# A change to a kernel

A Trainium2 kernel in raw Bass for eight cores. Each change is traced through the code before it is run; then its result is given, and at the end why.

## The inputs

From the reference program:

~~~python
kernel_name = 'mk_seq_postln_d1_jaxref_4096_abcd1f'
def setup_inputs(seed: int = 0):
    np.random.seed(seed)
    _w = jnp.asarray
    def _L0_attn_setup():
        import jax, jax.numpy as jnp
        import numpy as np
        B, T, D = (1, 2048, 4096)
        H, G = (32, 8)
        HD = D // H
        REP = H // G
        KV_DIM = 2 * HD * G
        key = jax.random.key(seed)
        k0, k1, k2, k3 = jax.random.split(key, 4)
        x = jax.random.normal(k0, (B, T, D), dtype=jnp.float32)
        Wq = jax.random.normal(k1, (D, D), dtype=jnp.float32) * 0.02
        Wkv = jax.random.normal(k2, (D, KV_DIM), dtype=jnp.float32) * 0.02
        Wo = jax.random.normal(k3, (D, D), dtype=jnp.float32) * 0.02
        bo = jnp.zeros((D,), dtype=jnp.float32)
        return {'x': x, 'Wq': Wq, 'Wkv': Wkv, 'Wo': Wo, 'bo': bo}
    _L0_attn_in = _L0_attn_setup()
    def _L0_ffn_setup():
        import jax, jax.numpy as jnp
        import numpy as np
        B_, S, D_IN, D_OUT = (4, 2048, 4096, 4096)
        N, RANK, ALPHA = (8, 16, 32)
        SCALE = ALPHA / RANK
        key = jax.random.key(seed)
        kx, ka, kb, kw, kbias = jax.random.split(key, 5)
        x = jax.random.normal(kx, (B_, S, D_IN), dtype=jnp.float32)
        lora_A = jax.random.normal(ka, (N, RANK, D_IN), dtype=jnp.float32) * (1.0 / np.sqrt(D_IN))
        lora_B = jax.random.normal(kb, (N, D_OUT, RANK), dtype=jnp.float32) * (1.0 / np.sqrt(RANK))
        W = jax.random.normal(kw, (D_OUT, D_IN), dtype=jnp.float32) * (1.0 / np.sqrt(D_IN))
        bias = jax.random.normal(kbias, (D_OUT,), dtype=jnp.float32) * 0.01
        lora_weights = jnp.full((N,), 1.0 / N, dtype=jnp.float32)
        return {'x': x, 'lora_A': lora_A, 'lora_B': lora_B, 'W': W, 'bias': bias, 'lora_weights': lora_weights}
    _L0_ffn_in = _L0_ffn_setup()
    _d = {
        "L0_attn_x": _L0_attn_in["x"],
        "L0_attn_Wq": _L0_attn_in["Wq"],
        "L0_attn_Wkv": _L0_attn_in["Wkv"],
        "L0_attn_Wo": _L0_attn_in["Wo"],
        "L0_attn_bo": _L0_attn_in["bo"],
        "L0_ffn_lora_A": _L0_ffn_in["lora_A"],
        "L0_ffn_lora_B": _L0_ffn_in["lora_B"],
        "L0_ffn_W": _L0_ffn_in["W"],
        "L0_ffn_bias": _L0_ffn_in["bias"],
        "L0_ffn_lora_weights": _L0_ffn_in["lora_weights"],
    }
    _x0 = _d["L0_attn_x"]
    _d["L0_attn_x"] = jax.random.normal(jax.random.fold_in(jax.random.key(seed), 1), (4, 2048, 4096), dtype=_x0.dtype)
    del _x0
    return _d
~~~

## The kernel

This version passes the check below. Parts that the changes do not touch are left out, as marked.

~~~python
import numpy as np
from contextlib import ExitStack
import concourse.bass as bass
import concourse.mybir as mybir
from concourse.bass_utils import run_bass_kernel_spmd
F32 = mybir.dt.float32
BF16 = mybir.dt.bfloat16
U8 = mybir.dt.uint8
AF = mybir.ActivationFunctionType
ALU = mybir.AluOpType
D = 4096
DC = 32
B = 4
T = 2048
TOK = 1024
H = 32
QTS = 8
NXT = 32
XW = 256
NB = 8
FW = 512
SM_SCALE = 1.0 / float(np.sqrt(128.0))
# ... lines 23 to 65 stand in the diff
    d_xo = nc.dram_tensor("xo", [QTS, NB, 128, FW], F32, kind="ExternalInput").ap()
    d_wq = nc.dram_tensor("wq", [H, 128, DC, 128], F32, kind="ExternalInput").ap()
    d_wo = nc.dram_tensor("wo", [NB, 128, DC, FW], F32, kind="ExternalInput").ap()
    d_wt = nc.dram_tensor("wt", [NB, 128, DC, FW], F32, kind="ExternalInput").ap()
    d_wkv = nc.dram_tensor("wkv", [128, DC, 512], F32, kind="ExternalInput").ap()
    d_lat = nc.dram_tensor("lat", [128, DC, 128], F32, kind="ExternalInput").ap()
    d_lbt = nc.dram_tensor("lbt", [128, D], F32, kind="ExternalInput").ap()
    d_lw = nc.dram_tensor("lw", [128, 1], F32, kind="ExternalInput").ap()
    d_bo = nc.dram_tensor("bo", [NB, FW], F32, kind="ExternalInput").ap()
# ... lines 75 to 82 stand in the diff
    def vf32(off, cols):
        return arena[:, off:off + 4 * cols].bitcast(F32)
    kv = vbf(OFF_KV, 32768).rearrange("p (g t w c) -> p g t w c", g=2, t=4, w=2)
    wkv = vbf(OFF_WKV, DC * 512)
    xt = [vbf(o, DC * XW) for o in OFF_XT]
    xm = vbf(OFF_XM, 4 * DC * XW).rearrange("p (s k c) -> p s k c", s=4, k=DC)
    wq = [vbf(OFF_WQ + 8192 * s, DC * 128) for s in range(2)]
    s_big = [vf32(o, 2048) for o in OFF_S_BIG]
    s_small = vf32(OFF_S_SMALL, 1024)
    p_big = [vbf(o, 2048) for o in OFF_P_BIG]
    p_small = [vbf(o, 1024) for o in OFF_P_SMALL]
    pt_big = [vbf(OFF_PT_BIG[0], 16 * 256), vbf(OFF_PT_BIG[1], 14 * 256)]
# ... lines 95 to 114 stand in the diff
    lw = small[:, 385:386]
    mv = small[:, 386:402].rearrange("p (i s) -> p i s", i=QTS)
    sd = small[:, 402:410]
    rstd = small[:, 410:418]
    nmr = small[:, 418:426]
    mx = small[:, 426:434]
# ... lines 121 to 137 stand in the diff
            return P[(i % 2) * 2 + a // 2][:, (a % 2) * 512:(a % 2) * 512 + 256]
        def s_ps(n):
# ... lines 140 to 145 stand in the diff
            return 7 - d % 4, d % 4
        def pieces(d):
            sb, ss = step_tiles(d)
            big, sml = (2 * sb + 2) * 128, (2 * ss + 2) * 128
            return [(0, sb, 0, 1024, 1), (0, ss, 0, sml, 0), (0, sb, 1024, big - 1024, 1),
                    (1, sb, 0, 1024, 3), (1, ss, 0, sml, 2), (1, sb, 1024, big - 1024, 3)]
# ... lines 152 to 156 left out
        def wq_piece(g, h, c):
            dst = wq[h % 2].rearrange("p (k w) -> p k w", k=DC)
            g.dma_start(out=dst[:, 4 * c:4 * c + 4, :],
                        in_=d_wq[h][:, 4 * c:4 * c + 4, :]).then_inc(S["wq%d" % (h % 2)], 16)
        def pool_program(g):
            for c in range(4):
                g.dma_start(out=wkv.rearrange("p (k w) -> p k w", k=DC)[:, 8 * c:8 * c + 8, :],
                            in_=d_wkv[:, 8 * c:8 * c + 8, :]).then_inc(S["wkv%d" % c], 16)
                g.dma_start(out=xt[x_slot(0)].rearrange("p (k w) -> p k w", k=DC)[:, 8 * c:8 * c + 8, :],
                            in_=d_xs[0][:, 8 * c:8 * c + 8, :]).then_inc(S["x0p%d" % c], 16)
            for i in range(1, NXT):
                if i >= 6:
                    g.wait_ge(S["t_kv"], 4 * (i - 6) + 4)
                g.dma_start(out=xt[x_slot(i)].rearrange("p (k w) -> p k w", k=DC),
# ... lines 171 to 173 left out
                        wq_piece(g, i - 26, c)
            g.wait_ge(S["t_kv"], 4 * NXT)
            g.dma_start(out=mask, in_=d_mask).then_inc(S["mask"], 16)
            for h in range(2, H):
                g.wait_ge(S["t_q"], 2 * (h - 2) + 2)
                for c in range(8):
# ... lines 180 to 208 stand in the diff
                if i == 0:
                    for c in range(4):
                        t.wait_ge(S["wkv%d" % c], 16)
                        t.wait_ge(S["x0p%d" % c], 16)
                        for a in range(4):
                            for kc in range(8 * c, 8 * c + 8):
                                if a < 2:
                                    mm = t.matmul(kv_acc(i, a), wkv[:, kc * 512 + a * 128:kc * 512 + a * 128 + 128],
                                                  x[:, kc * XW:(kc + 1) * XW], start=(kc == 0), stop=(kc == DC - 1))
                                else:
                                    mm = t.matmul(kv_acc(i, a), x[:, kc * XW + (a - 2) * 128:kc * XW + (a - 1) * 128],
                                                  wkv[:, kc * 512 + 256:kc * 512 + 512], start=(kc == 0), stop=(kc == DC - 1))
                            if c == 3:
                                mm.then_inc(S["t_kv"], 1)
                    continue
                t.wait_ge(S["x%d" % x_slot(i)], 16 * (x_turn(i) + (0 if x_slot(i) == x_slot(0) else 1)))
                for a in range(4):
                    if i >= 2 and a < 2:
                        t.wait_ge(S["a_kv"], 2 * (i - 2) + a + 1)
                    if i >= 2 and a >= 2:
                        t.wait_ge(S["v_kv"], 2 * (i - 2) + a - 1)
                    for kc in range(DC):
                        if a < 2:
                            mm = t.matmul(kv_acc(i, a), wkv[:, kc * 512 + a * 128:kc * 512 + a * 128 + 128],
                                          x[:, kc * XW:(kc + 1) * XW], start=(kc == 0), stop=(kc == DC - 1))
                        else:
                            mm = t.matmul(kv_acc(i, a), x[:, kc * XW + (a - 2) * 128:kc * XW + (a - 1) * 128],
                                          wkv[:, kc * 512 + 256:kc * 512 + 512], start=(kc == 0), stop=(kc == DC - 1))
                    mm.then_inc(S["t_kv"], 1)
            def q_products():
                for n in range(64):
                    h, hf = q_task(n)
                    t.wait_ge(S["wq%d" % (h % 2)], 128 * (h // 2 + 1))
                    if n < 2:
                        t.wait_ge(S["a_kv"], 2 * NXT)
                        t.wait_ge(S["v_kv"], 2 * NXT)
                    else:
                        t.wait_ge(S["a_q"], n - 1)
                    out = q_ps(n).rearrange("p (s c) -> p s c", s=2)
                    for kc in range(DC):
                        mm = t.matmul(out, wq[h % 2][:, kc * 128:(kc + 1) * 128], xm[:, 2 * hf:2 * hf + 2, kc, :],
                                      start=(kc == 0), stop=(kc == DC - 1))
# ... lines 251 to 286 stand in the diff
            def pv(d, small_one):
                p = d // 4
                g = p // 2
                sb, ss = step_tiles(d)
                if small_one:
                    tile, out, pt = ss, PV_SMALL, pt_small[d % 2]
                    t.wait_ge(S["tr0"], 16 * (d + 1))
                    t.wait_ge(S["tr2"], 16 * (d + 1))
                    if d >= 1:
                        t.wait_ge(S["a_ctx"], 2 * (d - 1) + 2)
                else:
# ... lines 298 to 300 left out
                    if d >= 1:
                        t.wait_ge(S["a_ctx"], 2 * (d - 1) + 1)
                for kc in range(2 * tile + 2):
                    mm = t.matmul(out, kv[:, g // 4, g % 4, 1, kc * 128:(kc + 1) * 128], pt[:, kc * 256:(kc + 1) * 256],
                                  start=(kc == 0), stop=(kc == 2 * tile + 1))
                mm.then_inc(S["t_pv"], 1)
            def scores(d, c):
                hh, tile, k0, nk, _ = pieces(d)[c]
# ... lines 309 to 311 left out
                if n < 2:
                    t.wait_ge(S["a_kv"], 2 * NXT)
                    t.wait_ge(S["v_kv"], 2 * NXT)
                else:
                    t.wait_ge(S["v_s"], n - 1)
                if d % 4 == 0 and c == 0:
                    t.wait_ge(S["a_q"], 4 * p + 4)
                for w0 in range(0, nk, 512):
                    w1 = min(nk, w0 + 512)
                    masked = c % 3 != 0 and w1 == nk
                    mm = t.matmul(s_ps(n)[:, w0:w1], qb[p % 2][hh][:, tile * 128:(tile + 1) * 128],
                                  kv[:, g // 4, g % 4, 0, k0 + w0:k0 + w1], start=True, stop=not masked)
                if c % 3 != 0:
                    if n == 1:
                        t.wait_ge(S["mask"], 16)
                    mm = t.matmul(s_ps(n)[:, nk - 256:nk], mask[:, 256:384], mask[:, 0:256], start=False, stop=True)
# ... lines 328 to 364 stand in the diff
                for a in range(2):
                    sc.wait_ge(S["t_kv"], 4 * i + a + 1)
                    dst = kv[:, a, t, 0, :].rearrange("p (k c) -> p k c", k=16)[:, 4 * jj + e:4 * jj + e + 3:2, :]
                    sc.copy(dst, kv_acc(i, a).rearrange("p (u c) -> p u c", u=2)).then_inc(S["a_kv"], 1)
            def q_out(n):
                h, hf = q_task(n)
                p = h // 2
                sc.wait_ge(S["t_q"], n + 1)
                if n % 4 == 0 and p >= 2:
                    sc.wait_ge(S["t_s"], 24 * (p - 1))
                sc.copy(qb[p % 2][h % 2][:, hf * 512:hf * 512 + 512], q_ps(n)).then_inc(S["a_q"], 1)
            def ctx_out(d, small_one):
                p = d // 4
# ... lines 378 to 386 stand in the diff
                hh = cls // 2
                last_piece = (1, 2, 4, 5)[cls]
                n = (2 * ss + 2) * 128 if cls % 2 == 0 else (2 * sb + 2) * 128
                src = s_small if cls % 2 == 0 else s_big[hh]
                dst = p_small[hh] if cls % 2 == 0 else p_big[hh]
                col = (d % 2) * 4 + cls
                sc.wait_ge(S["v_s"], 6 * d + last_piece + 1)
                if d >= 1:
                    sc.wait_ge(S["tr%d" % cls], 16 * d)
                sc.activation(dst[:, 0:n], src[:, 0:n], AF.Exp, bias=mx[:, col:col + 1], scale=-1.0,
                              accum_out=ls[:, col:col + 1]).then_inc(S["a_exp"], 1)
# ... lines 398 to 404 left out
                    ctx_out(d - 2, True)
                exp_row(d, 1)
                exp_row(d, 2)
                exp_row(d, 3)
                if d < 60:
                    q_out(4 + d)
# ... lines 411 to 433 stand in the diff
                t, e, jj = TILE_ORDER[i]
                for u in range(2):
                    kc = 2 * (2 * jj + u) + e
                    v.wait_ge(S["t_kv"], 4 * i + 2 + u + 1)
                    v.tensor_copy(kv[:, :, t, 1, kc * 128:(kc + 1) * 128],
                                  kv_acc(i, 2 + u).rearrange("p (g c) -> p g c", g=2)).then_inc(S["v_kv"], 1)
            def shifted(d, c):
                hh, tile, k0, nk, cls = pieces(d)[c]
                n = 6 * d + c
                col = (d % 2) * 4 + cls
                v.wait_ge(S["t_s"], n + 1)
                if cls == 0 and d >= 1:
                    v.wait_ge(S["a_exp"], 4 * (d - 1) + 3)
                if cls == 2:
                    v.wait_ge(S["a_exp"], 4 * d + 1)
                if cls % 2 == 1 and k0 == 0 and d >= 1:
                    v.wait_ge(S["a_exp"], 4 * (d - 1) + cls + 1)
                if cls % 2 == 1 and k0 == 0:
                    v.tensor_scalar(s_big[hh][:, 0:1024], s_ps(n)[:, 0:1024], -SM_SCALE, None, ALU.mult, ALU.min,
                                    accum_out=mx1[:, cls:cls + 1]).then_inc(S["v_s"], 1)
                elif cls % 2 == 1:
                    v.wait_ge(S["v_s"], n - 1)
                    v.tensor_scalar(s_big[hh][:, 1024:1024 + nk], s_ps(n)[:, 0:nk], -SM_SCALE, mx1[:, cls:cls + 1],
                                    ALU.mult, ALU.min, accum_out=mx[:, col:col + 1]).then_inc(S["v_s"], 1)
                else:
                    v.tensor_scalar(s_small[:, 0:nk], s_ps(n)[:, 0:nk], -SM_SCALE, None, ALU.mult, ALU.min,
                                    accum_out=mx[:, col:col + 1]).then_inc(S["v_s"], 1)
            def inverse(d, cls):
                col = (d % 2) * 4 + cls
                v.wait_ge(S["a_exp"], 4 * d + cls + 1)
                v.reciprocal(li[:, col:col + 1], ls[:, col:col + 1]).then_inc(S["v_l"], 1)
            def normed(d, cls):
# ... lines 466 to 469 left out
                col = (d % 2) * 4 + cls
                v.wait_ge(S["v_l"], 4 * d + cls + 1)
                v.tensor_scalar_mul(p[:, 0:n], p[:, 0:n], li[:, col:col + 1]).then_inc(S["v_p"], 1)
            for d in range(64):
# ... lines 474 to 478 left out
                    normed(d - 1, 2)
                    inverse(d - 1, 3)
                shifted(d, 2)
                if d >= 1:
                    normed(d - 1, 3)
# ... lines 484 to 561 stand in the diff
                sb, ss = step_tiles(d)
                hh = cls // 2
                tile = ss if cls % 2 == 0 else sb
                nk = 2 * tile + 2
                src = p_small[hh] if cls % 2 == 0 else p_big[hh]
                dst = pt_small[d % 2] if cls % 2 == 0 else pt_big[d % 2]
                sy.wait_ge(S["v_p"], 4 * d + cls + 1)
                if d >= 2:
# ... lines 570 to 646 stand in the diff
                pool_program(g)
            @block.sync
            def _(sy):
                sp_program(sy)
            @block.tensor
# ... lines 652 to 657 left out
            def _(sc):
                act_program(sc)
    return nc
def _stage_inputs(L0_attn_x, L0_attn_Wq, L0_attn_Wkv, L0_attn_Wo, L0_attn_bo,
# ... lines 662 to 673 left out
    lw = np.asarray(L0_ffn_lora_weights, f32)
    wt = np.ascontiguousarray(W.T.reshape(DC, 128, NB, FW).transpose(2, 1, 0, 3))
    lat = np.ascontiguousarray(lA.reshape(128, D).T.reshape(DC, 128, 128).transpose(1, 0, 2))
    lbt = np.ascontiguousarray(lB.transpose(0, 2, 1).reshape(128, D))
# ... lines 678 to 685 left out
    for c in range(8):
# ... lines 687 to 704 left out
        mask = np.zeros((128, 384), f32)
# ... lines 706 to 724 left out
~~~

## The check

Each version is built for the chip and then run in the instruction-level simulator with its race detector on. The run must end, and the outputs must be finite and agree with the reference within bounds. A version can fail by a data race, a semaphore race, a deadlock, NaN or inf, wrong values, a read of memory that it has not written, or a refusal by the build. The simulator fills memory that was never written with NaN and refuses most reads of bytes that still belong to an earlier tile.

## Change 1, to the kernel above

~~~diff
--- before.py
+++ after.py
@@ -23,43 +23,49 @@
 EPS = 1e-5
 MASK_NEG = -1.0e30
 LORA_SCALE = 2.0
-SCRATCH = 4096
-ARENA_BYTES = 223232
-OFF_KV = 0
-OFF_XM = 65536
-OFF_WQ = 131072
-OFF_CTX0 = 147456
+SCRATCH = 2048
+ARENA_BYTES = 225280
+OFF_CTX = 0
+OFF_KV = 8192
+OFF_XM = 73728
+OFF_WQ = 139264
 OFF_S_BIG = (155648, 163840)
 OFF_S_SMALL = 172032
 OFF_P_BIG = (176128, 180224)
 OFF_P_SMALL = (184320, 186368)
 OFF_PT_BIG = (188416, 196608)
 OFF_PT_SMALL = (203776, 206848)
-OFF_MASK = 210944
-OFF_SMALL = 212992
-OFF_Q = (215040, 219136)
-OFF_WKV = 147456
-OFF_XT = (65536, 81920, 98304, 114688, 180224, 196608)
-OFF_WB = (65536, 98304)
-OFF_XCH = (131072, 133120, 135168, 137216)
-OFF_BBC = (139264, 141312)
-OFF_RST = (143360, 145408)
-OFF_ROW = (155648, 172032)
-OFF_YROW = (188416, 196608)
-OFF_LBT32 = 155648
-OFF_HB = 204800
-OFF_LAT = 57344
-OFF_LBTB = 215040
+OFF_Q = (212992, 217088)
+OFF_MASK = 221184
+OFF_SMALL = 223232
+OFF_WKV = 155648
+OFF_XT = (73728, 90112, 106496, 122880, 188416, 204800)
+OFF_ROW = (73728, 90112, 106496, 122880, 139264, 155648, 172032, 188416)
+OFF_RING = (65536, 67584, 69632, 71680, 204800, 206848, 208896, 210944, 212992, 215040)
+NR = 10
+NE = 8
+OFF_HB = 217088
+OFF_BBC = 219136
+OFF_LBT = 221952
 _CACHED = {}
 TILE_ORDER = ([(t, e, jj) for t in range(3) for e in range(2) for jj in range(4)]
               + [(3, 1, jj) for jj in range(4)] + [(3, 0, jj) for jj in range(4)])
-FIRST_TILES = (7, 0, 6, 1, 5, 2, 4, 3)
+TILES = (7, 0, 6, 1, 5, 2, 4, 3)
 def x_slot(i):
     return (i + 2) % 6
 def x_turn(i):
     return sum(1 for k in range(i) if x_slot(k) == x_slot(i))
-def task_tile(n):
-    return FIRST_TILES[n] if n < 8 else n % 8
+def begin(gb, j):
+    if gb < 7:
+        return 33 * gb + j
+    if gb == 7:
+        return 33 * gb + 2 * j
+    if gb == 8:
+        return 2 * j
+    return 41 + 34 * (gb - 9) + (j if gb < 15 else 2 * j)
+LAT0 = 2 * DC * NB // 4
+WT0 = LAT0 + 4
+UNITS = WT0 + LAT0
 def build_nc():
     nc = bass.Bass("TRN2", target_bir_lowering=False, dynamic_dma_scratch_size=SCRATCH)
     d_xs = nc.dram_tensor("xs", [NXT, 128, DC, XW], F32, kind="ExternalInput").ap()
@@ -75,8 +81,6 @@
     d_bi = nc.dram_tensor("bi", [NB, FW], F32, kind="ExternalInput").ap()
     d_mask = nc.dram_tensor("mask", [128, 384], F32, kind="ExternalInput").ap()
     d_out = nc.dram_tensor("out", [QTS, 128, D], F32, kind="ExternalOutput").ap()
-    d_r1 = nc.dram_tensor("r1sc", [QTS, NB, 128, FW], F32, kind="Internal").ap()
-    d_r2 = nc.dram_tensor("r2sc", [QTS, NB, 128, FW], F32, kind="Internal").ap()
     arena = nc.alloc_sbuf_tensor("arena", [128, ARENA_BYTES], U8).ap()
     def vbf(off, cols):
         return arena[:, off:off + 2 * cols].bitcast(BF16)
@@ -95,20 +99,13 @@
     pt_small = [vbf(OFF_PT_SMALL[0], 6 * 256), vbf(OFF_PT_SMALL[1], 8 * 256)]
     mask = vbf(OFF_MASK, 384)
     qb = [[vbf(OFF_Q[s] + 2048 * i, TOK) for i in range(2)] for s in range(2)]
-    ctx0 = vbf(OFF_CTX0, 4 * TOK).rearrange("p (k c) -> p k c", k=4)
-    ctxr = vbf(OFF_KV, 28 * TOK).rearrange("p (k c) -> p k c", k=28)
-    def ctx(k):
-        return ctx0[:, k, :] if k < 4 else ctxr[:, k - 4, :]
-    wb = [vbf(o, DC * FW) for o in OFF_WB]
-    xch = [vf32(o, FW) for o in OFF_XCH]
-    bbc = [vf32(o, FW) for o in OFF_BBC]
-    rst = [vf32(o, FW) for o in OFF_RST]
+    ctx = vbf(OFF_CTX, 32 * TOK).rearrange("p (k c) -> p k c", k=32)
     row = [vf32(o, D) for o in OFF_ROW]
-    yrow = [vbf(o, D) for o in OFF_YROW]
-    lbt32 = vf32(OFF_LBT32, D)
+    early = [vbf(OFF_ROW[1] + 2048 * u, 1024) for u in range(NE)]
+    ring = [vbf(o, 1024) for o in OFF_RING]
     hb = vbf(OFF_HB, TOK)
-    lat = vbf(OFF_LAT, DC * 128)
-    lbtb = vbf(OFF_LBTB, D)
+    bbc = vf32(OFF_BBC, FW)
+    lbt = vbf(OFF_LBT, FW)
     small = vf32(OFF_SMALL, 512)
     bn = small[:, 0:384].rearrange("p (i b s) -> p i b s", i=QTS, b=NB)
     eps = small[:, 384:385]
@@ -121,17 +118,17 @@
     mx1 = small[:, 434:438]
     ls = small[:, 438:446]
     li = small[:, 446:454]
+    lws = small[:, 454:455]
     with ExitStack() as es:
         P = [es.enter_context(nc.psum_tensor(f"P{i}", [128, 1024], F32))[:] for i in range(4)]
         names = (
             [f"x{i}" for i in range(6)] + [f"x0p{i}" for i in range(4)] + [f"wkv{i}" for i in range(4)]
-            + ["wq0", "wq1", "mask", "ini", "lat", "lbt", "bbc0", "bbc1"]
-            + [f"tr{i}" for i in range(4)]
-            + [f"wb{s}{i}" for s in range(2) for i in range(8)]
-            + [f"xch{i}" for i in range(4)] + ["rst0", "rst1", "row0", "row1", "r1c0", "r1c1", "yt0", "yt1", "out0", "out1"]
-            + ["t_kv", "t_q", "t_s", "t_pv", "t_g", "t_h",
-               "a_kv", "a_q", "a_exp", "a_ctx", "a_h", "a_sd", "a_y",
-               "v_ini", "v_kv", "v_s", "v_l", "v_p", "v_xb", "v_r", "v_bn", "v_mv", "v_rs", "v_nm", "v_y", "v_lb"]
+            + ["wq0", "wq1", "mask", "ini", "lbt", "bbc", "out"]
+            + [f"tr{i}" for i in range(4)] + [f"we{i}" for i in range(NE)] + [f"wr{i}" for i in range(NR)]
+            + [f"xr{i}" for i in range(QTS)]
+            + ["t_kv", "t_q", "t_s", "t_pv", "t_g", "t_w", "t_t", "t_h",
+               "a_kv", "a_q", "a_exp", "a_ctx", "a_h", "a_sd", "a_y", "a_t",
+               "v_ini", "v_kv", "v_s", "v_l", "v_p", "v_n", "v_x", "v_r", "v_bn", "v_mv", "v_rs", "v_nm", "v_y", "v_t"]
         )
         S = {n: es.enter_context(nc.semaphore(n)) for n in names}
         def kv_acc(i, a):
@@ -140,6 +137,8 @@
             return P[n % 2]
         def q_ps(n):
             return P[2][:, (n % 2) * 512:(n % 2) * 512 + 512]
+        bank = [P[i][:, 512 * u:512 * u + 512] for i in (2, 0, 1, 3) for u in range(2)]
+        SECOND = (4, 5, 6, 7, 5, 4, 7, 6)
         PV_BIG = P[3][:, 0:256]
         PV_SMALL = P[3][:, 512:768]
         def step_tiles(d):
@@ -180,29 +179,43 @@
                     if h >= 4:
                         g.wait_ge(S["t_s"], 6 * (2 * h - 6) + c)
                     wq_piece(g, h, c)
-            for b in range(2 * NB):
-                src = d_wo[b] if b < NB else d_wt[b - NB]
-                dst = wb[b % 2].rearrange("p (k w) -> p k w", k=DC)
-                if b == 0:
-                    g.wait_ge(S["t_q"], 62)
-                elif b == 1:
-                    g.wait_ge(S["t_q"], 64)
+            g.wait_ge(S["t_q"], 62)
+            for u in range(NE):
+                g.wait_ge(S["t_s"], 6 * 58 + u)
+                for k in range(2):
+                    g.dma_start(out=early[u][:, 512 * k:512 * k + 512],
+                                in_=d_wo[0][:, 2 * u + k, :]).then_inc(S["we%d" % u], 16)
+            g.wait_ge(S["t_pv"], 128)
+            for u in range(NE, UNITS):
+                if u >= NE + NR:
+                    unit_free(g, u - NR)
+                dst = ring[(u - NE) % NR]
+                if u < LAT0:
+                    src = d_wo[u // 16][:, 2 * (u % 16):2 * (u % 16) + 2, :]
+                elif u < WT0:
+                    src = d_lat[:, 8 * (u - LAT0):8 * (u - LAT0) + 8, :]
                 else:
-                    g.wait_ge(S["t_g"], 8 * (b - 1))
-                for c in range(8):
-                    if b == 0:
-                        g.wait_ge(S["t_s"], 6 * 58 + c)
-                        for kc in range(4 * c, 4 * c + 4):
-                            g.dma_start(out=dst[:, kc, :], in_=src[:, kc, :]).then_inc(S["wb0%d" % c], 16)
-                        continue
-                    if b == 1 and c == 0:
-                        for cls in range(4):
-                            g.wait_ge(S["tr%d" % cls], 16 * 64)
-                    g.dma_start(out=dst[:, 4 * c:4 * c + 4, :],
-                                in_=src[:, 4 * c:4 * c + 4, :]).then_inc(S["wb%d%d" % (b % 2, c)], 16)
-                if b == 2:
-                    g.wait_ge(S["t_pv"], 128)
-                    g.dma_start(out=lat.rearrange("p (k w) -> p k w", k=DC), in_=d_lat).then_inc(S["lat"], 16)
+                    b, c = (u - WT0) // 16, (u - WT0) % 16
+                    src = d_wt[b][:, 2 * c:2 * c + 2, :]
+                    if c == 12:
+                        if b >= 1:
+                            g.wait_ge(S["t_g"], 8 * (NB + b))
+                        g.dma_start(out=lbt, in_=d_lbt[:, b * FW:(b + 1) * FW]).then_inc(S["lbt"], 16)
+                g.dma_start(out=dst.rearrange("p (k w) -> p k w", k=src.shape[1]),
+                            in_=src).then_inc(S["wr%d" % ((u - NE) % NR)], 16)
+        def unit_free(g, u):
+            if u >= WT0:
+                g.wait_ge(S["t_w"], 15 * NB + u - WT0 + 1)
+            elif u >= LAT0:
+                g.wait_ge(S["t_h"], 2)
+            elif u % 16 == 15:
+                g.wait_ge(S["t_g"], 8 * (u // 16) + 8)
+            else:
+                g.wait_ge(S["t_w"], 15 * (u // 16) + u % 16 + 1)
+        def unit_of(gb, kc):
+            return 16 * gb + kc // 2 if gb < NB else WT0 + 16 * (gb - NB) + kc // 2
+        def unit_at(u):
+            return early[u] if u < NE else ring[(u - NE) % NR]
         def pe_program(t):
             for i in range(NXT):
                 x = xt[x_slot(i)]
@@ -251,36 +264,88 @@
                         if kc == DC - 1:
                             mm.then_inc(S["t_q"], 1)
                         yield
-            def g_products(n, k0, k1):
-                b, i = n // 8, task_tile(n)
-                out = q_ps(n)
-                if k0 == 0:
-                    if n < 2:
+            def unit_here(u):
+                if u < NE:
+                    t.wait_ge(S["we%d" % u], 32)
+                else:
+                    t.wait_ge(S["wr%d" % ((u - NE) % NR)], 16 * ((u - NE) // NR + 1))
+            def wide(gb, j, kc):
+                i = TILES[j]
+                if kc == 0:
+                    if gb == 0 and j < 2:
                         t.wait_ge(S["a_q"], 64)
+                    elif gb == 0 and j < 6:
+                        t.wait_ge(S["v_s"], 384)
+                    elif gb == 0:
+                        t.wait_ge(S["a_ctx"], 128)
+                    elif gb == NB:
+                        t.wait_ge(S["v_t"], 2 * j + 2)
+                        t.wait_ge(S["a_t"], (2, 4, 6, 8, 12, 12, 16, 16)[j])
+                        if j == 5:
+                            t.wait_ge(S["a_h"], 2)
                     else:
-                        t.wait_ge(S["v_r"], n - 1)
-                for kc in range(k0, k1):
-                    if n % 8 == 0 and kc % 4 == 0:
-                        t.wait_ge(S["wb%d%d" % (b % 2, kc // 4)], 16 * (b // 2 + 1) + (0 if b % 2 else 48))
-                    if n < 8 and kc == 30:
-                        t.wait_ge(S["a_ctx"], 2 * (60 + min(i, 7 - i)) + (1 if i >= 4 else 2))
-                    if b == NB and kc == 0:
-                        t.wait_ge(S["yt%d" % (i % 2)], 32 * (i // 2 + 1))
-                    last = kc == DC - 1 and b < NB
-                    mm = t.matmul(out, ctx(kc)[:, i * 128:(i + 1) * 128], wb[b % 2][:, kc * FW:(kc + 1) * FW],
-                                  start=(kc == 0), stop=last)
+                        t.wait_ge(S["v_r"], 8 * (gb - 1) + j + 1)
+                if kc < DC:
+                    if j == 0 and kc % 2 == 0:
+                        unit_here(unit_of(gb, kc))
+                    w = unit_at(unit_of(gb, kc))[:, (kc % 2) * FW:(kc % 2) * FW + FW]
+                    last = gb < NB and kc == DC - 1
+                    mm = t.matmul(bank[j], ctx[:, kc, i * 128:(i + 1) * 128], w, start=(kc == 0), stop=last)
                     if last:
                         mm.then_inc(S["t_g"], 1)
-                    yield
-                if b >= NB:
-                    if n == 8 * NB:
-                        t.wait_ge(S["v_lb"], 1)
-                        t.wait_ge(S["a_h"], 1)
-                    if n == 8 * NB + 4:
+                    elif j == 7 and kc % 2 == 1:
+                        mm.then_inc(S["t_w"], 1)
+                else:
+                    if j == 0:
+                        t.wait_ge(S["lbt"], 16 * (gb - NB + 1))
                         t.wait_ge(S["a_h"], 2)
-                    t.matmul(out, hb[:, i * 128:(i + 1) * 128], lbtb[:, (b - NB) * FW:(b - NB + 1) * FW],
+                    t.matmul(bank[j], hb[:, i * 128:(i + 1) * 128], lbt,
                              start=False, stop=True).then_inc(S["t_g"], 1)
-                    yield
+            def wave(first, last, step):
+                for j in range(8):
+                    for gb in range(first, last):
+                        kc = step - begin(gb, j)
+                        if 0 <= kc < (DC if gb < NB else DC + 1) and not (gb == 0 and j < 6 and kc < 2 * NE):
+                            wide(gb, j, kc)
+            def turned_rows(j):
+                i = TILES[j]
+                for gr in range(4):
+                    owner = j if gr % 2 == 0 else SECOND[j]
+                    out = bank[owner].bitcast(BF16)
+                    if gr == 0:
+                        t.wait_ge(S["v_y"], j + 1)
+                        if j >= 4:
+                            t.wait_ge(S["a_t"], (2, 10, 6, 14)[j - 4])
+                        if j == 6:
+                            t.wait_ge(S["a_h"], 1)
+                    elif gr == 1:
+                        if j < 4:
+                            t.wait_ge(S["v_r"], 8 * (NB - 1) + SECOND[j] + 1)
+                        elif j % 2 == 0:
+                            t.wait_ge(S["a_t"], (4, 8)[j // 2 - 2])
+                        else:
+                            t.wait_ge(S["v_t"], (10, 14)[j // 2 - 2])
+                    elif gr == 2:
+                        t.wait_ge(S["a_y"], j + 1)
+                        t.wait_ge(S["v_t"], 2 * j + 1)
+                    else:
+                        t.wait_ge(S["a_t"], 2 * j + 1)
+                    for k in range(8):
+                        mm = t.transpose(out[:, k * 128:(k + 1) * 128], ctx[:, 8 * gr + k, i * 128:(i + 1) * 128],
+                                         mask[:, 256:384])
+                    mm.then_inc(S["t_t"], 1)
+            def lora(hf):
+                if hf == 0:
+                    for u in range(4):
+                        unit_here(LAT0 + u)
+                t.wait_ge(S["v_t"], 8 * hf + 8)
+                t.wait_ge(S["a_t"], 8 * hf + 8)
+                for s, pair in enumerate(((3, 0), (1, 2))[hf]):
+                    for kc in range(DC):
+                        mm = t.matmul(bank[6 - hf][:, s * 256:s * 256 + 256],
+                                      unit_at(LAT0 + kc // 8)[:, (kc % 8) * 128:(kc % 8) * 128 + 128],
+                                      ctx[:, kc, pair * 256:pair * 256 + 256], start=(kc == 0), stop=(kc == DC - 1))
+                mm.then_inc(S["t_h"], 1)
             def some(products, n):
                 for _ in range(n):
                     next(products)
@@ -328,37 +393,36 @@
                 mm.then_inc(S["t_s"], 1)
             q = q_products()
             some(q, 128)
-            early = [g_products(0, 0, 30), g_products(1, 0, 30), g_products(0, 30, 32), g_products(1, 30, 32)]
             for d in range(64):
                 for c in range(6):
                     scores(d, c)
                     if d < 60:
                         some(q, (4, 4, 6, 6, 4, 8)[c])
                     elif d < 62:
-                        some(early[d - 60], 5)
-                    elif d == 62 and c >= 4:
-                        some(early[c - 2], 2)
+                        for kc in range(8 * (d - 60) + c, 8 * (d - 60) + (c + 1 if c < 5 else 8)):
+                            wide(0, 0, kc)
+                            wide(0, 1, kc)
                     if d >= 2 and c < 2:
                         pv(d - 2, c == 1)
             pv(62, False)
             pv(62, True)
-            for n in range(2, 4):
-                some(g_products(n, 0, 32), 32)
+            for kc in range(2 * NE):
+                for j in range(2, 6):
+                    wide(0, j, kc)
             pv(63, False)
             pv(63, True)
-            for n in range(4, 64):
-                some(g_products(n, 0, 32), 32)
-            for n in range(64, 128):
-                if n in (64, 68):
-                    hf = (n - 64) // 4
-                    t.wait_ge(S["lat"], 16)
-                    t.wait_ge(S["yt0"], 32 * (2 + 2 * hf))
-                    t.wait_ge(S["yt1"], 32 * (2 + 2 * hf))
-                    for kc in range(DC):
-                        mm = t.matmul(P[0][:, hf * 512:hf * 512 + 512], lat[:, kc * 128:(kc + 1) * 128],
-                                      ctx(kc)[:, hf * 512:hf * 512 + 512], start=(kc == 0), stop=(kc == DC - 1))
-                    mm.then_inc(S["t_h"], 1)
-                some(g_products(n, 0, 32), 33)
+            for step in range(begin(NB - 1, 7) + DC):
+                wave(0, NB, step)
+            for j in range(4):
+                turned_rows(j)
+            lora(0)
+            for j in range(4, 8):
+                turned_rows(j)
+                wave(NB, 2 * NB, 2 * (j - 4))
+                wave(NB, 2 * NB, 2 * (j - 4) + 1)
+            lora(1)
+            for step in range(8, begin(2 * NB - 1, 7) + DC + 1):
+                wave(NB, 2 * NB, step)
         def act_program(sc):
             for i in range(NXT):
                 t, e, jj = TILE_ORDER[i]
@@ -378,9 +442,7 @@
                 sb, ss = step_tiles(d)
                 tile, src = (ss, PV_SMALL) if small_one else (sb, PV_BIG)
                 sc.wait_ge(S["t_pv"], 2 * d + (2 if small_one else 1))
-                k = 2 * p
-                both = ctx0[:, k:k + 2, :] if k < 4 else ctxr[:, k - 4:k - 2, :]
-                sc.copy(both[:, :, tile * 128:(tile + 1) * 128],
+                sc.copy(ctx[:, 2 * p:2 * p + 2, tile * 128:(tile + 1) * 128],
                         src.rearrange("p (u c) -> p u c", u=2)).then_inc(S["a_ctx"], 1)
             def exp_row(d, cls):
                 sb, ss = step_tiles(d)
@@ -411,23 +473,44 @@
             for d in (62, 63):
                 ctx_out(d, False)
                 ctx_out(d, True)
-            for i in range(QTS):
-                sc.wait_ge(S["v_mv"], i + 1)
-                sc.activation(sd[:, i:i + 1], mv[:, i, 1:2], AF.Sqrt, bias=eps, scale=1.0).then_inc(S["a_sd"], 1)
-                sc.wait_ge(S["v_nm"], i + 1)
-                if i >= 2:
-                    sc.wait_ge(S["yt%d" % (i % 2)], 32 * (i // 2))
-                sc.activation(yrow[i % 2][:, 2048:4096], row[i % 2][:, 2048:4096], AF.Identity,
-                              bias=nmr[:, i:i + 1], scale=rstd[:, i:i + 1]).then_inc(S["a_y"], 1)
-            for hf in range(2):
+            def deviation(m):
+                j = m % 8
+                sc.wait_ge(S["v_mv"], m + 1)
+                sc.activation(sd[:, j:j + 1], mv[:, j, 1:2], AF.Sqrt, bias=eps, scale=1.0).then_inc(S["a_sd"], 1)
+                sc.wait_ge(S["v_nm"], m + 1)
+            def second_half(j):
+                deviation(j)
+                i = TILES[j]
+                sc.activation(ctx[:, 16:32, i * 128:(i + 1) * 128], row[j][:, 2048:4096].rearrange("p (k c) -> p k c", k=16),
+                              AF.Identity, bias=nmr[:, j:j + 1], scale=rstd[:, j:j + 1]).then_inc(S["a_y"], 1)
+            def odd_groups(j):
+                i = TILES[j]
+                for gr in (1, 3):
+                    sc.wait_ge(S["t_t"], 4 * j + gr + 1)
+                    sc.copy(ctx[:, 8 * gr:8 * gr + 8, i * 128:(i + 1) * 128],
+                            bank[SECOND[j]].bitcast(BF16).rearrange("p (k c) -> p k c", k=8)).then_inc(S["a_t"], 1)
+            def lora_out(hf):
                 sc.wait_ge(S["t_h"], hf + 1)
-                sc.copy(hb[:, hf * 512:hf * 512 + 512], P[0][:, hf * 512:hf * 512 + 512]).then_inc(S["a_h"], 1)
-            for i in range(QTS):
-                sc.wait_ge(S["v_mv"], QTS + i + 1)
-                sc.activation(sd[:, i:i + 1], mv[:, i, 1:2], AF.Sqrt, bias=eps, scale=1.0).then_inc(S["a_sd"], 1)
-                sc.wait_ge(S["v_nm"], QTS + i + 1)
-                sc.activation(row[i % 2][:, 2048:4096], row[i % 2][:, 2048:4096], AF.Identity,
-                              bias=nmr[:, i:i + 1], scale=rstd[:, i:i + 1]).then_inc(S["a_y"], 1)
+                first, second = ((3, 0), (1, 2))[hf]
+                sc.activation(hb[:, first * 256:first * 256 + 256], bank[6 - hf][:, 0:256], AF.Copy, scale=lws)
+                sc.activation(hb[:, second * 256:second * 256 + 256], bank[6 - hf][:, 256:512],
+                              AF.Copy, scale=lws).then_inc(S["a_h"], 1)
+            second_half(0)
+            second_half(1)
+            sc.wait_ge(S["v_ini"], 2)
+            for j in range(4):
+                second_half(j + 2)
+                odd_groups(j)
+            second_half(6)
+            second_half(7)
+            lora_out(0)
+            for j in range(4, 8):
+                odd_groups(j)
+            lora_out(1)
+            for j in range(8):
+                deviation(8 + j)
+                sc.activation(row[j][:, 2048:4096], row[j][:, 2048:4096], AF.Identity,
+                              bias=nmr[:, j:j + 1], scale=rstd[:, j:j + 1]).then_inc(S["a_y"], 1)
         def dve_program(v):
             v.memset(eps, EPS).then_inc(S["v_ini"], 1)
             for i in range(NXT):
@@ -484,78 +567,84 @@
                 inverse(d, 0)
                 shifted(d, 3)
                 normed(d, 0)
-                if d == 63:
-                    g_out(v, 0)
                 shifted(d, 4)
                 inverse(d, 1)
                 shifted(d, 5)
                 normed(d, 1)
-                if d == 63:
-                    g_out(v, 1)
             inverse(63, 2)
             normed(63, 2)
             inverse(63, 3)
             normed(63, 3)
-            for n in range(2, 128):
-                if n == 16:
-                    v.wait_ge(S["lbt"], 16)
-                    v.wait_ge(S["ini"], 16)
-                    v.tensor_scalar(lbtb, lbt32, lw, LORA_SCALE, ALU.mult, ALU.mult).then_inc(S["v_lb"], 1)
-                g_out(v, n)
-                b, i = n // 8, task_tile(n)
-                if b % NB == NB - 1:
-                    rows_out(v, b // NB, i)
-        def g_out(v, n):
-            b, i = n // 8, task_tile(n)
-            x = xch[n % 4]
-            v.wait_ge(S["xch%d" % (n % 4)], 16 * (n // 4 + 1))
-            if n % 8 == 0:
-                v.wait_ge(S["bbc%d" % (b % 2)], 16 * (b // 2 + 1))
-            if b >= NB:
-                if n == 8 * NB:
-                    v.wait_ge(S["v_rs"], QTS)
-                v.tensor_scalar(x, x, mv[:, i, 0:1], rstd[:, i:i + 1],
-                                ALU.subtract, ALU.mult).then_inc(S["v_xb"], 1)
-                v.wait_ge(S["v_xb"], xb_count(n) - 1)
-            v.tensor_tensor(x, x, bbc[b % 2], ALU.add).then_inc(S["v_xb"], 1)
-            dst = row[i % 2][:, 3584:4096] if b % NB == NB - 1 else rst[n % 2]
-            v.wait_ge(S["t_g"], n + 1)
-            if b % NB != NB - 1:
-                before = stores_before(n)
-                if before:
-                    v.wait_ge(S["rst%d" % (n % 2)], 16 * before)
-            elif b == NB - 1:
-                if i >= 2:
-                    v.wait_ge(S["a_y"], i - 1)
-                    v.wait_ge(S["r1c%d" % (i % 2)], 16 * (i // 2))
-            elif i < 2:
-                v.wait_ge(S["a_y"], QTS)
-                v.wait_ge(S["r1c%d" % i], 64)
-            else:
-                v.wait_ge(S["out%d" % (i % 2)], 32 * (i // 2))
-            v.wait_ge(S["v_xb"], xb_count(n))
-            v.tensor_tensor(dst, q_ps(n), x, ALU.add).then_inc(S["v_r"], 1)
-            v.wait_ge(S["v_r"], n + 1)
-            v.bn_stats(bn[:, i, b % NB, :], dst).then_inc(S["v_bn"], 1)
-        def xb_count(n):
-            return n + 1 if n < 64 else 64 + 2 * (n - 63)
-        def stores_before(n):
-            return sum(1 for k in range(n) if k % 2 == n % 2 and (k // 8) % NB != NB - 1)
-        def rows_out(v, ln, i):
-            m = QTS * ln + i
-            v.wait_ge(S["v_bn"], 64 * ln + 56 + i + 1)
-            v.bn_aggr(mv[:, i, :], bn[:, i, :, :]).then_inc(S["v_mv"], 1)
-            v.wait_ge(S["a_sd"], m + 1)
-            v.reciprocal(rstd[:, i:i + 1], sd[:, i:i + 1]).then_inc(S["v_rs"], 1)
-            v.wait_ge(S["v_rs"], m + 1)
-            v.wait_ge(S["row%d" % (i % 2)], 16 * (4 * ln + i // 2 + 1))
-            v.scalar_tensor_tensor(nmr[:, i:i + 1], mv[:, i, 0:1], -1.0, rstd[:, i:i + 1],
-                                   ALU.mult, ALU.mult).then_inc(S["v_nm"], 1)
-            dst = row[i % 2] if ln else yrow[i % 2]
-            if not ln and i >= 2:
-                v.wait_ge(S["yt%d" % (i % 2)], 32 * (i // 2))
-            v.tensor_scalar(dst[:, 0:2048], row[i % 2][:, 0:2048], mv[:, i, 0:1], rstd[:, i:i + 1],
-                            ALU.subtract, ALU.mult).then_inc(S["v_y"], 1)
+            v.wait_ge(S["ini"], 16)
+            v.tensor_scalar(lws, lw, LORA_SCALE, None, ALU.mult).then_inc(S["v_ini"], 1)
+            def prepared(gb, j):
+                x = row[j][:, (gb % NB) * FW:(gb % NB + 1) * FW]
+                if gb < NB:
+                    v.wait_ge(S["xr%d" % j], 16 * (gb + 1))
+                else:
+                    if gb == NB:
+                        v.wait_ge(S["v_y"], j + 1)
+                        v.wait_ge(S["a_y"], j + 1)
+                    v.tensor_scalar(x, x, mv[:, j, 0:1], rstd[:, j:j + 1],
+                                    ALU.subtract, ALU.mult).then_inc(S["v_n"], 1)
+                    v.wait_ge(S["v_n"], 8 * (gb - NB) + j + 1)
+                if j == 0:
+                    v.wait_ge(S["bbc"], 16 * (gb + 1))
+                v.tensor_tensor(x, x, bbc, ALU.add).then_inc(S["v_x"], 1)
+            def block_out(gb, j):
+                x = row[j][:, (gb % NB) * FW:(gb % NB + 1) * FW]
+                v.wait_ge(S["v_x"], 8 * gb + j + 1)
+                v.wait_ge(S["t_g"], 8 * gb + j + 1)
+                v.tensor_tensor(x, bank[j], x, ALU.add).then_inc(S["v_r"], 1)
+                v.wait_ge(S["v_r"], 8 * gb + j + 1)
+                v.bn_stats(bn[:, j, gb % NB, :], x).then_inc(S["v_bn"], 1)
+            def rows_out(ln, j):
+                m = QTS * ln + j
+                i = TILES[j]
+                block_out(NB * ln + NB - 1, j)
+                v.wait_ge(S["v_bn"], 64 * ln + 56 + j + 1)
+                v.bn_aggr(mv[:, j, :], bn[:, j, :, :]).then_inc(S["v_mv"], 1)
+                v.wait_ge(S["a_sd"], m + 1)
+                v.reciprocal(rstd[:, j:j + 1], sd[:, j:j + 1]).then_inc(S["v_rs"], 1)
+                v.wait_ge(S["v_rs"], m + 1)
+                v.scalar_tensor_tensor(nmr[:, j:j + 1], mv[:, j, 0:1], -1.0, rstd[:, j:j + 1],
+                                       ALU.mult, ALU.mult).then_inc(S["v_nm"], 1)
+                x = row[j][:, 0:2048]
+                if ln == 0:
+                    v.tensor_scalar(ctx[:, 0:16, i * 128:(i + 1) * 128], x.rearrange("p (k c) -> p k c", k=16),
+                                    mv[:, j, 0:1], rstd[:, j:j + 1], ALU.subtract, ALU.mult).then_inc(S["v_y"], 1)
+                else:
+                    v.tensor_scalar(x, x, mv[:, j, 0:1], rstd[:, j:j + 1],
+                                    ALU.subtract, ALU.mult).then_inc(S["v_y"], 1)
+            def even_groups(j):
+                i = TILES[j]
+                for gr in (0, 2):
+                    v.wait_ge(S["t_t"], 4 * j + gr + 1)
+                    v.tensor_copy(ctx[:, 8 * gr:8 * gr + 8, i * 128:(i + 1) * 128],
+                                  bank[j].bitcast(BF16).rearrange("p (k c) -> p k c", k=8)).then_inc(S["v_t"], 1)
+            for gb in range(NB):
+                for j in range(8):
+                    prepared(gb, j)
+                if gb < NB - 1:
+                    for j in range(8):
+                        block_out(gb, j)
+            rows_out(0, 0)
+            rows_out(0, 1)
+            for j in range(4):
+                rows_out(0, j + 2)
+                even_groups(j)
+            rows_out(0, 6)
+            rows_out(0, 7)
+            for j in range(4, 8):
+                even_groups(j)
+            for gb in range(NB, 2 * NB):
+                for j in range(8):
+                    prepared(gb, j)
+                if gb < 2 * NB - 1:
+                    for j in range(8):
+                        block_out(gb, j)
+            for j in range(8):
+                rows_out(1, j)
         def sp_program(sy):
             sy.dma_start(out=lw, in_=d_lw).then_inc(S["ini"], 16)
             def turned(d, cls):
@@ -570,77 +659,36 @@
                     sy.wait_ge(S["t_pv"], 2 * (d - 2) + (2 if cls % 2 == 0 else 1))
                 out = dst[:, 0:nk * 256].rearrange("p (k u c) -> p k u c", u=2, c=128)[:, :, hh, :]
                 sy.dma_start_transpose(out=out, in_=src[:, 0:nk * 128]).then_inc(S["tr%d" % cls], 16)
-            def residual(n):
-                b, i = n // 8, task_tile(n)
-                if n == 0:
-                    sy.wait_ge(S["t_q"], 64)
-                if n == 64:
-                    sy.wait_ge(S["rst0"], 16 * 28)
-                    sy.wait_ge(S["rst1"], 16 * 28)
-                if n == 120:
-                    sy.wait_ge(S["r1c0"], 64)
-                    sy.wait_ge(S["r1c1"], 64)
-                src = d_xo[i, b] if b < NB else d_r1[i, b - NB]
-                sy.dma_start(out=xch[n % 4], in_=src).then_inc(S["xch%d" % (n % 4)], 16)
-            def bias(b):
-                src = d_bo[b:b + 1, :] if b < NB else d_bi[b - NB:b - NB + 1, :]
-                sy.dma_start(out=bbc[b % 2], in_=src.broadcast_to([128, FW])).then_inc(S["bbc%d" % (b % 2)], 16)
-            def row_in(ln, i):
-                src = d_r2 if ln else d_r1
-                sy.dma_start(out=row[i % 2][:, 0:3584].rearrange("p (b c) -> p b c", b=7),
-                             in_=src[i, 0:7].rearrange("b p c -> p b c")).then_inc(S["row%d" % (i % 2)], 16)
+            def residual(gb, j):
+                if gb >= 1:
+                    sy.wait_ge(S["v_x"], 8 * (gb - 1) + j + 1)
+                elif j == 1:
+                    sy.wait_ge(S["t_w"], NE)
+                sy.dma_start(out=row[j][:, gb * FW:(gb + 1) * FW], in_=d_xo[TILES[j], gb]).then_inc(S["xr%d" % j], 16)
+            def bias(gb):
+                if gb >= 1:
+                    sy.wait_ge(S["v_x"], 8 * gb)
+                src = d_bo[gb:gb + 1, :] if gb < NB else d_bi[gb - NB:gb - NB + 1, :]
+                sy.dma_start(out=bbc, in_=src.broadcast_to([128, FW])).then_inc(S["bbc"], 16)
             for d in range(64):
-                if d == 60:
-                    for n in range(4):
-                        residual(n)
-                    bias(0)
-                    bias(1)
                 for cls in range(4):
                     turned(d, cls)
-            sy.wait_ge(S["a_exp"], 256)
-            sy.dma_start(out=lbt32, in_=d_lbt).then_inc(S["lbt"], 16)
-            for n in range(128):
-                b, i = n // 8, task_tile(n)
-                ln = b // NB
-                sy.wait_ge(S["v_r"], n + 1)
-                if b % NB != NB - 1:
-                    sy.dma_start(out=(d_r2 if ln else d_r1)[i, b % NB], in_=rst[n % 2]).then_inc(S["rst%d" % (n % 2)], 16)
-                elif b == NB - 1:
-                    sy.dma_start(out=d_r1[i, b], in_=row[i % 2][:, 3584:4096]).then_inc(S["r1c%d" % (i % 2)], 16)
-                if n + 4 < 128:
-                    residual(n + 4)
-                if n % 8 == 7 and b + 2 < 2 * NB:
-                    bias(b + 2)
-                if n == 55 or n == 119:
-                    sy.wait_ge(S["rst0"], 16 * 28 * (1 + ln))
-                    sy.wait_ge(S["rst1"], 16 * 28 * (1 + ln))
-                    if ln == 0:
-                        sy.wait_ge(S["v_lb"], 1)
-                        sy.wait_ge(S["t_pv"], 128)
-                    else:
-                        sy.wait_ge(S["a_y"], QTS)
-                        sy.wait_ge(S["v_y"], QTS)
-                    row_in(ln, 0)
-                    row_in(ln, 1)
-                if b % NB == NB - 1:
-                    m = QTS * ln + i
-                    sy.wait_ge(S["v_y"], m + 1)
-                    if ln == 0:
-                        sy.wait_ge(S["a_y"], m + 1)
-                        sy.dma_start_transpose(out=ctx0[:, :, i * 128:(i + 1) * 128],
-                                               in_=yrow[i % 2][:, 0:512]).then_inc(S["yt%d" % (i % 2)], 16)
-                        sy.dma_start_transpose(out=ctxr[:, :, i * 128:(i + 1) * 128],
-                                               in_=yrow[i % 2][:, 512:4096]).then_inc(S["yt%d" % (i % 2)], 16)
-                    else:
-                        sy.dma_start(out=d_out[i][:, 0:2048], in_=row[i % 2][:, 0:2048]).then_inc(S["out%d" % (i % 2)], 16)
-                        sy.wait_ge(S["a_y"], m + 1)
-                        sy.dma_start(out=d_out[i][:, 2048:4096], in_=row[i % 2][:, 2048:4096]).then_inc(S["out%d" % (i % 2)], 16)
-                        if i + 2 < QTS:
-                            sy.wait_ge(S["out%d" % (i % 2)], 32 * (i // 2 + 1))
-                    if i + 2 < QTS:
-                        row_in(ln, i + 2)
-            sy.wait_ge(S["out0"], 128)
-            sy.wait_ge(S["out1"], 128)
+            sy.wait_ge(S["t_pv"], 128)
+            bias(0)
+            for j in (0, 2, 3, 4, 5, 6, 7, 1):
+                residual(0, j)
+            for gb in range(1, NB):
+                for j in range(8):
+                    residual(gb, j)
+                bias(gb)
+            for gb in range(NB, 2 * NB):
+                bias(gb)
+            for j in range(8):
+                sy.wait_ge(S["v_y"], 8 + j + 1)
+                sy.dma_start(out=d_out[TILES[j]][:, 0:2048], in_=row[j][:, 0:2048]).then_inc(S["out"], 16)
+                sy.wait_ge(S["a_y"], 8 + j + 1)
+                sy.dma_start(out=d_out[TILES[j]][:, 2048:4096], in_=row[j][:, 2048:4096]).then_inc(S["out"], 16)
+            sy.wait_ge(S["out"], 256)
         with nc.Block() as block:
             @block.gpsimd
             def _(g):
~~~

### Trace

1. Hunks in order.
- Constants: arena 225280, scratch 2048, new offsets, `TILES`, `begin`, `LAT0`, `WT0`, `UNITS`.
- The DRAM scratch tensors `r1sc` and `r2sc` go.
- Views: `ctx` is one tensor, eight fp32 `row`s, `early`, `ring`, `hb`, one `bbc`, `lbt`, `lws`.
- Semaphores: `we*`, `wr*`, `xr*`, `t_w`, `t_t`, `a_t`, `v_t`, `v_n`, `v_x` are new.
- PSUM: `bank[0..7]` over P2, P0, P1, P3, and `SECOND`.
- Pool: weights stream in 2 KiB units.
- PE: `wide`, `wave`, `turned_rows`, `lora`.
- ACT: `second_half`, `odd_groups`, `lora_out`.
- DVE: `prepared`, `block_out`, `rows_out`, `even_groups`.
- SP: residuals go straight into `row`, and outputs leave from it.

2. Space. 225280 + 2048 = 227328, the same sum as the old 223232 + 4096. The top of the arena: Q 212992 to 221184, mask to 221952, lbt to 222976, small 223232 to 225280. These four do not overlap one another. Whether 2048 of scratch suffices for the Pool DMAs is not stated by the Trainium skill.

3. Does `ctx` at 0 overwrite live KV at 8192? Group G of KV sits at 8192 + 8192G. Pairs 2G and 2G+1 write `ctx` bytes 8192G to 8192G + 8192, which is KV of group G-1. The first such copy, d = 8G, waits `t_pv` 16G + 1, which follows both products of d = 8G-1. The TensorE page says matmuls complete in program order, so the old group is finished. Group 7 lies at 65536, under ring slots 0 to 3, and Pool waits `t_pv` 128 before filling them.

4. Early units: `early[u]` covers 90112 to 106496, which is `xm` slab 1. Pool waits `t_q` 62. `q_task` is left out, but the old code put weights over slabs 0 and 1 under the same count, so the last two products do not read slab 1. PE runs kc 0..7 at d = 60 and 8..15 at d = 61, each waiting `we` 32, the sum of two DMAs. Banks 0 and 1 are guarded by `a_q` 64, banks 2 to 5 by `v_s` 384, banks 6 and 7 by `a_ctx` 128.

5. `row[1]` is that same early slab. SP's `residual(0, 1)` waits `t_w` 8. `t_w` rises at j = 7 with odd kc, so 8 is kc = 15, at wave step 22. Does PE need DVE before step 22? Block gb = 1 starts only at step 33, so no cycle forms here. The other rows wait for `t_pv` 128.

6. First wave counts. `t_g` rises in the order 8gb + j: gb = 0 ends at steps 31 to 38, gb = 1 starts ending at 64, gb = 7 ends at 262 + 2j. `t_w` gives 15 per block, matching `15 * (u // 16) + u % 16 + 1`. For u = 18 the slot's former unit is 8, so Pool waits `t_w` 9, which is kc = 17 at j = 7. Ten units cover the widest lag, 14 steps for gb = 7. The ring holds.

7. DVE, gb = 0 to 6: `prepared` for eight j, then `block_out` for eight j. `v_x` counts 8gb + j + 1, and `v_r` the same. SP's `bias(gb)` waits `v_x` 8gb, so the one `bbc` is free. After gb = 6, `v_r` stands at 56. For gb = 7 only `prepared` runs in the loop.

8. DVE then issues, in order: `rows_out(0, 0)`, `rows_out(0, 1)`, and for j = 0: `rows_out(0, 2)`, `even_groups(0)`. Each `rows_out` does one `block_out(7, j)`, so `v_r` goes 57, 58, 59. Their handshake with ACT, `v_mv` to `a_sd` and then `v_nm`, is met: ACT runs `second_half(0)`, `second_half(1)`, passes `v_ini` 2 (memset plus `lws`), then `second_half(2)`.

9. `even_groups(0)` waits `t_t` 1 for gr = 0 and `t_t` 3 for gr = 2. Can PE reach 3? PE, having finished the first wave, enters `turned_rows(0)`. Group 0 waits `v_y` 1, transposes into bank 0 and gives `t_t` 1. Group 1 has owner `SECOND[0]` = 4 and waits `t.wait_ge(S["v_r"], 8 * (NB - 1) + SECOND[j] + 1)`, which is 56 + 4 + 1 = 61.

10. Who raises `v_r` from 59 to 61? Only `block_out` increments it, on DVE. The 60th is inside `rows_out(0, 3)`, which the loop issues at j = 1, and the 61st inside `rows_out(0, 4)` at j = 2. Both stand behind `even_groups(0)` in DVE's in-order stream. `even_groups(0)` gets past gr = 0 and stops at `t_t` 3, which needs PE's groups 1 and 2, that is, PE past `v_r` 61.

11. Could another path free it? ACT after `second_half(2)` is in `odd_groups(0)`, waiting `t_t` 2, which PE also owes. Pool stops at a full ring. SP stops at `bias(8)` or soon after, waiting on `v_x`, and SP raises none of the counts involved. The circle is closed: DVE waits for PE's third transpose group, PE waits for DVE's block 4 of gb = 7. No timing alters it, since each engine's order is fixed.

12. The later places. Banks for j = 4 to 7 wait on `a_t` 2, 10, 6, 14, which match the last odd groups held in banks 4, 5, 6, 7. Transposes write 8 × 128 bf16 = 2 KiB, one bank, at unit step. `lora` uses banks 6 and 5 after `v_t` and `a_t`. In the second wave block 9 starts at step 41 + j, after block 8's end at 2j + 32. Final `out` is 16 × 16 = 256. These counts agree, but are never reached.

13. Weighing. No unordered access was found before the first turning phase, and the new names there have writers. The build refusing something unseen, such as the smaller scratch, is possible only. The circle between `even_groups(0)` and `turned_rows(0)` group 1 is certain on every schedule: `v_r` rests at 59 against 61, `t_t` at 1 against 3. The forecast is a hang in the simulator.

Verdict before the run: it deadlocks (chance of passing: 3 in 100).

### Result

The version deadlocked.

~~~text
DeadlockException: Deadlock detected!
simulate(): machine quiescent with 5 timeline(s) still parked — deadlock:
  Core 0: PE waits for DVE, DVE waits for PE.
  Core 0: PE is stuck at I-13624 (EventSemaphore, just before kernel.py:334): v_r (Sem174) is 59 and must be >= 61. DVE I-19145 (TensorTensor, kernel.py:598) would add 1, but comes 4 instructions after I-19141, where DVE is stuck; 68 more instructions would add to it.
  Core 0: DVE is stuck at I-19141 (EventSemaphore, just before kernel.py:623): t_t (Sem157) is 1 and must be >= 3. PE I-13632 (Matmult, kernel.py:334) would add 1, but comes 8 instructions after I-13624, where PE is stuck; 30 more instructions would add to it.
  Core 0: ACT is stuck at I-21128 (EventSemaphore, just before kernel.py:490): t_t (Sem157) is 1 and must be >= 2. PE I-13632 (Matmult, kernel.py:334) would add 1, but comes 8 instructions after I-13624, where PE is stuck; 30 more instructions would add to it.
  Core 0: SP is stuck at I-2060 (EventSemaphore, just before kernel.py:672): v_x (Sem173) is 64 and must be >= 72. DVE I-19236 (TensorTensor, kernel.py:593) would add 1, but comes 95 instructions after I-19141, where DVE is stuck; 63 more instructions would add to it.
  Core 0: PL is stuck at I-899 (EventSemaphore, just before kernel.py:204): t_h (Sem158) is 0 and must be >= 2. PE I-13832 (Matmult, kernel.py:345) would add 1, but comes 208 instructions after I-13624, where PE is stuck; 1 more instruction would add to it.
~~~

## Trying a fix

Steps 9 to 11 found it: PE needs `v_r` 61 but has 59, and DVE needs `t_t` 3 but has 1. A repair must issue `rows_out(0, j + 4)` before `even_groups(j)`, and ACT must run four `second_half` calls first to supply `a_sd`.

~~~diff
--- before.py
+++ after.py
@@ -498,10 +498,10 @@
             second_half(0)
             second_half(1)
+            second_half(2)
+            second_half(3)
             sc.wait_ge(S["v_ini"], 2)
             for j in range(4):
-                second_half(j + 2)
+                second_half(j + 4)
                 odd_groups(j)
-            second_half(6)
-            second_half(7)
             lora_out(0)
             for j in range(4, 8):
@@ -631,9 +631,9 @@
             rows_out(0, 0)
             rows_out(0, 1)
+            rows_out(0, 2)
+            rows_out(0, 3)
             for j in range(4):
-                rows_out(0, j + 2)
+                rows_out(0, j + 4)
                 even_groups(j)
-            rows_out(0, 6)
-            rows_out(0, 7)
             for j in range(4, 8):
                 even_groups(j)
~~~

`v_r` now reaches 61, 62, 63 and 64 before the four `even_groups` calls that need them, and ACT supplies `a_sd` 5 to 8 before each matching wait. The order within every counter stays the same, so no wait value changes. The remaining risk is a fault hidden behind the hang: the bf16 transposes, `lora` with its uncounted first activation, the second wave or the final stores. Their printed counts agree, which favours a pass. Chance of passing: 77 in 100.

The patched version passed the check.

The pass confirms that reordering DVE and ACT cures the cycle and that the later phases run; the patched version was not run on a chip. It gives up draining row 0's transposes before DVE has issued `rows_out` for rows 3 and 4. "A repair must issue `rows_out(0, j + 4)`" is false: of that call only `block_out(7, j + 4)`, with the blocks before it, had to come first, and only before the gr = 2 part of `even_groups(j)`, because gr = 0 waits for a group that PE gives without it. "ACT must run four `second_half` calls first" is false as well: with only the `block_out` calls moved ahead, DVE would need no further `a_sd` before the drain, and ACT could keep its order. In the patch, which moves whole `rows_out` calls, five `second_half` calls precede `odd_groups(0)`. `SECOND` with its waits is another place to mend.

## Why change 1 failed

The rule comes from the code: each engine waits in its own program order, so when the draining engine itself raises a count that another engine needs before it can feed a drain, it must raise that count ahead of the wait for that drain. Before the change the rows were turned by SP's `dma_start_transpose`, out of `yrow`, and no transpose borrowed a PSUM bank that DVE had still to empty. A chip would hang too: the hang page names unsatisfiable semaphore waits as a cause.

The trace in hindsight. Steps 8 to 11 decided it, and they hold. Step 11's "SP stops at `bias(8)` or soon after" is settled as the wait in `bias(9)`. Its "Pool stops at a full ring" is the wait for `lora` to release the LAT units. The counts that step 12 left unreached were reached by the patched version, which passed. Step 4 rested on `q_task`, which is left out, and step 2 left the smaller scratch open; the patched version keeps both as they were and passes.

To carry over. When a change makes one engine's loop alternate producing blocks with draining another engine's results, count what the producer has issued before each drain and compare it with every count the other engine needs to feed that drain.
